# A change to a kernel

A Trainium2 kernel in raw Bass. Each change is traced through the code before it is run; then its result is given, and at the end why.

## The inputs

From the reference program:

~~~python
kernel_name = 'mk_conv_preact_d4_conv_nhwc256_0eda12'
~~~

The reference program's inputs, by name, type and shape:

~~~text
x: float32 [8, 32, 32, 256]
L0_conv_Wq: float32 [256, 256]
L0_conv_Wk: float32 [256, 256]
L0_conv_Wv: float32 [256, 256]
L0_conv_Wo: float32 [256, 256]
L0_conv_ln_g: float32 [32]
L0_conv_ln_b: float32 [32]
L1_conv_W_up: float32 [1024, 256]
L1_conv_conv_w: float32 [512, 1, 4]
L1_conv_conv_b: float32 [512]
L1_conv_Wq: float32 [128, 4, 4]
L1_conv_Wk: float32 [128, 4, 4]
L1_conv_Wv: float32 [128, 4, 4]
L1_conv_W_i: float32 [8, 1536]
L1_conv_b_i: float32 [8]
L1_conv_W_f: float32 [8, 1536]
L1_conv_b_f: float32 [8]
L1_conv_norm_w: float32 [512]
L1_conv_skip: float32 [512]
L1_conv_W_down: float32 [256, 512]
L2_conv_qkv_w: float32 [768, 256]
L2_conv_qkv_b: float32 [768]
L2_conv_proj_w: float32 [256, 256]
L2_conv_proj_b: float32 [256]
L2_conv_rpb: float32 [8, 13, 13]
L3_conv_w_qkv: float32 [768, 256]
L3_conv_w_qn: float32 [32]
L3_conv_w_kn: float32 [32]
L3_conv_w_wp: float32 [16, 256]
L3_conv_b_wp: float32 [16]
L3_conv_w_on: float32 [256]
L3_conv_w_out: float32 [256, 256]
~~~

## The kernel

This version passes the check below. Parts that the changes do not touch are left out, as marked.

~~~python
import concourse.bass as bass
from concourse import mybir
from contextlib import ExitStack
import numpy as np
F32 = mybir.dt.float32
BF16 = mybir.dt.bfloat16
ALU = mybir.AluOpType
ACT = mybir.ActivationFunctionType
AX = mybir.AxisListType
B, SIDE, C = 8, 32, 256
T = SIDE * SIDE
P = 128
NT = T // P
HALVES = C // P
ROWS = P // SIDE
NH = 8
HD = C // NH
BANK = 512
INNER = 512
DH = INNER // NH
IT = INNER // P
TAPS = 4
WIN = 7
NEG = -1.0e30
MASKW = (2 * (NT - 1) * ROWS + ROWS) * SIDE
class Layer:
    def __init__(self, nc, ctx, tag):
        self.nc, self.ctx, self.tag, self.sems = nc, ctx, tag, []
        self.ps = ctx.enter_context(nc.psum_tensor(tag + "_psum", [P, 8 * BANK], F32))
    def sb(self, name, shape, dt=F32):
        return self.ctx.enter_context(self.nc.sbuf_tensor(self.tag + "_" + name, shape, dt))
    def sem(self, name):
        s = self.ctx.enter_context(self.nc.semaphore(self.tag + "_" + name))
        self.sems.append(s)
        return s
# ... lines 36 to 43 left out
        self.sem, self.n = sem, 0
# ... lines 45 to 50 left out
def shape_constants():
# ... lines 52 to 54 left out
    part = np.arange(P)
    pr, pc = part // SIDE, part % SIDE
    half = 1.0 / 10000.0 ** np.linspace(0.0, 1.0, HD // 2)
# ... lines 58 to 75 left out
    row = 32 * (head // 2) + head % 2
# ... lines 77 to 83 left out
    c["strip_pick"] = np.kron(np.eye(IT), np.ones((32, 1))).astype(f)
    c["spread"] = np.zeros((P, P), f)
    c["head_sum"] = np.zeros((P, 32), f)
    c["head_ones"] = np.zeros((P, 2 * 32), f)
    for r in range(2):
        c["spread"][r::32, r * DH:(r + 1) * DH] = 1.0
# ... lines 90 to 105 stand in the diff
        q = 4 * t + np.arange(TILE)
        k = min(max(4 * t - WIN // 2, 0), SIDE - KEYS) + np.arange(KEYS)
        first = np.clip(q - WIN // 2, 0, SIDE - WIN)
        return k[None] - q[:, None] + WIN - 1, (k[None] >= first[:, None]) & (k[None] < first[:, None] + WIN)
    lines = [line(t) for t in (0, 3, BANDS - 1)]
    shape = (9, TILE, TILE, KEYS, KEYS)
# ... lines 112 to 117 left out
def groupnorm(nc, L, g, x_in, xn, bank, b, load=None):
    with nc.Block() as block:
        if load is not None:
            @block.sync
            def _(sp):
                sp.dma_start(x_in[:, :, :], load[b, :, :, :]).then_inc(g.loaded, 16)
        @block.vector
        def _(dve):
# ... lines 126 to 151 left out
        def _(pe):
# ... lines 153 to 156 left out
        def _(act):
# ... lines 158 to 175 left out
def load_all(nc, L, pairs):
    done = L.sem("weights")
    with nc.Block() as block:
        @block.sync
        def _(sp):
# ... lines 181 to 185 left out
        def _(act):
# ... lines 187 to 194 left out
    def __init__(self, L, parts=None):
# ... lines 196 to 245 left out
class Ring:
    def __init__(self, L, order, count, first, width):
        self.at = {name: n for n, name in enumerate(order)}
        self.ps, self.count, self.first, self.width = L.ps, count, first, width
        self.full = [L.sem(f"ring{s}_full") for s in range(count)]
        self.taken = [L.sem(f"ring{s}_taken") for s in range(count)]
    def where(self, name):
        n = self.at[name]
        return n % self.count, n // self.count
    def region(self, name):
        c0 = self.first + self.where(name)[0] * self.width
        return self.ps[:, c0:c0 + self.width]
# ... lines 258 to 269 left out
    def took(self, name):
        return self.taken[self.where(name)[0]]
# ... lines 272 to 314 left out
        src = ring.region(("gn", b))[:, 0:2 * HALVES].rearrange("p (h k) -> p h k", k=2)
# ... lines 316 to 328 left out
    def apply(self, nc, pool, xn, b, hf, s=slice(0, T)):
        return nc.gpsimd.tensor_scalar(xn[:, hf, s], self.x(b)[:, hf, s], self.negm[:, hf:hf + 1], self.rstd[:, hf:hf + 1],
                                       ALU.add, ALU.mult)
TILE = 4
KEYS = TILE + WIN - 1
NKEY = KEYS * KEYS
BANDS = SIDE // TILE
STEP = 4
STEPS = T // TILE ** 2 // STEP
# ... lines 338 to 354 left out
def layer0(nc, A, x, y, added):
    with ExitStack() as ctx:
        L = Layer(nc, ctx, "l0")
        PS = L.ps
        ring = Ring(L, layer0_order(), 3, 0, T)
        vstep, pstep = Chain(L.sem("vstep")), Chain(L.sem("pstep"))
# ... lines 361 to 380 left out
        O = L.sb("O", [P, HALVES, T])
# ... lines 382 to 432 left out
        with nc.Block() as block:
# ... lines 434 to 493 left out
                def scores(H, n):
                    N, g, m, J = quad(H, n)
                    if n == 0:
                        pe.wait_ge(rot_done, 2 * (H + 1))
                    for p in range(2):
                        name = ("s", N, p)
                        ring.may_fill(pe, name)
                        out = ring.region(name)
                        for a in range(2):
                            r = (2 * p + a) * HD
                            i = nc.tensor.matmul(out[:, a * BANK:(a + 1) * BANK], qk[r:r + HD, g, 1, J * P:(J + 1) * P],
                                                 qk[r:r + HD, g, 0, m * BANK:(m + 1) * BANK], start=True, stop=True)
                        i.then_inc(ring.filled(name), 1)
# ... lines 507 to 548 left out
            def _(dve):
# ... lines 550 to 554 left out
                def rotate(name):
                    H = name[1]
                    U = 2 * H + (name[0] == "k")
# ... lines 558 to 754 left out
CHUNKS = BANK // P
# ... lines 756 to 771 left out
        N = u * CHUNKS + t
# ... lines 773 to 778 left out
def layer1(nc, A, x, y, rows_c, rows_e):
    with ExitStack() as ctx:
        L = Layer(nc, ctx, "l1")
        PS = L.ps
        ring = Ring(L, layer1_order(), 3, 0, T)
        vstep, astep, pstep = Chain(L.sem("vstep")), Chain(L.sem("astep")), Chain(L.sem("pstep"))
# ... lines 785 to 810 left out
        O = [L.sb(f"O{s}", [P, IT, BANK]) for s in range(2)]
# ... lines 812 to 833 left out
        NV = CHUNKS * 2 * NH
# ... lines 835 to 848 left out
        folded, wq_ready, consts_ready = L.sem("folded"), L.sem("wq_ready"), L.sem("consts_ready")
        first_loaded, rest_loaded = L.sem("first_loaded"), L.sem("rest_loaded")
# ... lines 851 to 867 left out
        with nc.Block() as block:
# ... lines 869 to 943 left out
            def _(pe):
# ... lines 945 to 1011 left out
                def scores(N):
                    u, name = N // CHUNKS, ("s", N)
                    if N % CHUNKS == 0:
                        for p in range(2):
                            ring.is_taken(pe, ("q", u, p))
                    ring.may_fill(pe, name)
                    for h in range(NH):
                        r, i = (h % 2) * DH, h // 2
                        c0 = (h % 2) * BANK + i * P
                        m = nc.tensor.matmul(ring.region(name)[:, c0:c0 + P], xa[u % 3][r:r + DH, i, chunk(N)],
                                             qq[u % 2][r:r + DH, i, chunk(N)], start=True, stop=True)
                    m.then_inc(ring.filled(name), 1)
# ... lines 1024 to 1077 left out
                def fold():
                    G = 2 * NH
# ... lines 1080 to 1109 left out
            def _(dve):
# ... lines 1111 to 1174 left out
                def sums(N):
# ... lines 1176 to 1178 left out
                    if N < LAST:
                        if not last(N):
                            U = out[:, 0:IT * D2].rearrange("p (i d) -> p i d", d=D2)
# ... lines 1182 to 1232 left out
                def constants():
                    G = 2 * NH
# ... lines 1235 to 1282 left out
            def _(act):
# ... lines 1284 to 1363 left out
                def copy_out(N):
# ... lines 1365 to 1368 left out
                    bank = PS[:, (6 + N % 2) * BANK:(7 + N % 2) * BANK].rearrange("p (i n) -> p i n", n=P)
# ... lines 1370 to 1381 left out
                for u, t in layer1_steps():
# ... lines 1383 to 1410 left out
                    if t == 1 and u % 2 == 0 and u // 2 + 1 < B:
                        norm.root(nc, act, u // 2 + 1)
                        if u == -2:
                            act.wait_ge(folded, 1)
                            nc.scalar.activation(wq[:, :, :].rearrange("p i n -> p (i n)"), PS[:, 7 * BANK:8 * BANK], ACT.Copy,
                                                 scale=DH ** -0.5).then_inc(wq_ready, 1)
                            act.wait_ge(consts_ready, 1)
            @block.gpsimd
            def _(pool):
# ... lines 1420 to 1448 left out
                for u, t in layer1_steps():
# ... lines 1450 to 1457 left out
                    if t == 1:
                        if 0 <= n < UNITS:
                            row_args(n)
                        if b is not None:
                            apply(b)
                            if u == -2:
                                pool.wait_ge(consts_ready, 1)
# ... lines 1465 to 1472 left out
class Tiles:
    def __init__(self, L, keys, side, vimg, slots):
# ... lines 1475 to 1481 stand in the diff
        self.inv = L.sb("inv", [P, 4, STEP])
        self.pt = L.sb("PT", [P, 2, BANK])
        self.v = L.sb("V_windows", [P, slots, STEP, C])
        self.s_ready, self.l_ready, self.e_ready = L.sem("s_ready"), L.sem("l_ready"), L.sem("e_ready")
        self.inv_ready, self.p_ready = L.sem("inv_ready"), L.sem("p_ready")
        self.turned, self.pt_ready, self.weighed = L.sem("turned"), L.sem("pt_ready"), L.sem("weighed")
# ... lines 1488 to 1490 left out
    def start_row(self, t):
        return 4 * t if self.side > SIDE else min(max(4 * t - WIN // 2, 0), SIDE - KEYS)
# ... lines 1493 to 1515 stand in the diff
            pe.wait_ge(self.pt_ready, N - 1)
        for i in range(STEP):
            c0 = (2 + N % 2) * BANK + i * P
            m = nc.tensor.transpose(self.ps[0:NKEY, c0:c0 + P], self.logits[:, N % 4, i, :], self.ident[:, :])
        m.then_inc(self.turned, 1)
    def weigh(self, nc, pe, N):
        pe.wait_ge(self.pt_ready, N + 1)
        pe.wait_ge(self.v_loaded[N % self.slots], 16 * STEP * (N // self.slots + 1))
        if N % (STEPS // 2) == 0 and N > 0:
            pe.wait_ge(self.o_copied, HALVES * (N // (STEPS // 2)))
        for i in range(STEP):
            _, tr, tc = self.tile(N, i)
            for g in range(HALVES):
                for a in range(4):
                    h = 4 * g + a
                    out = self.ps[a * HD:(a + 1) * HD, (4 + g) * BANK:(5 + g) * BANK].rearrange("p (r c) -> p r c", c=SIDE)
# ... lines 1532 to 1538 stand in the diff
        if N >= 4:
            dve.wait_ge(self.turned, N - 3)
        for i in range(STEP):
            c0 = N % 2 * BANK + i * NKEY
            nc.vector.tensor_tensor_reduce(out=self.logits[:, N % 4, i, :], in0=self.ps[:, c0:c0 + NKEY], in1=adds(N, i),
                                           scale=-gain, scalar=3.0e38, op0=ALU.add, op1=ALU.min,
                                           accum_out=self.low[:, N % 4, i:i + 1]).then_inc(self.l_ready, 1)
    def invert(self, nc, dve, N):
        dve.wait_ge(self.e_ready, STEP * (N + 1))
        nc.vector.reciprocal(self.inv[:, N % 4, :], self.total[:, N % 4, :]).then_inc(self.inv_ready, 1)
    def copy_turned(self, nc, dve, N):
        dve.wait_ge(self.turned, N + 1)
        if N >= 2:
            dve.wait_ge(self.weighed, N - 1)
        nc.vector.tensor_copy(self.pt[0:NKEY, N % 2, :],
                              self.ps[0:NKEY, (2 + N % 2) * BANK:(3 + N % 2) * BANK]).then_inc(self.pt_ready, 1)
    def exps(self, nc, act, N):
        for i in range(STEP):
            act.wait_ge(self.l_ready, STEP * N + i + 1)
# ... lines 1558 to 1560 left out
    def scale(self, nc, pool, N):
# ... lines 1562 to 1565 left out
    def gather(self, sp, N):
        if N >= self.slots:
            sp.wait_ge(self.weighed, N - self.slots + 1)
        for i in range(STEP):
            b, tr, tc = self.tile(N, i)
            src = bass.AP(self.vimg[b % 2].tensor, (self.start_row(tr) * self.side + self.start_row(tc)) * C,
                          [[self.side * C, KEYS], [C, KEYS], [1, C]])
# ... lines 1573 to 1578 stand in the diff
    for b in range(B):
        for n in range(STEPS):
# ... lines 1581 to 1596 left out
def layer2(nc, A, x, y, vimg):
    with ExitStack() as ctx:
        L = Layer(nc, ctx, "l2")
        PS = L.ps
        ring = Ring(L, layer2_order(), 2, 6 * BANK, BANK)
        vstep, pstep = Chain(L.sem("vstep")), Chain(L.sem("pstep"))
        wqkv = L.sb("w_qkv", [P, HALVES, 3 * C])
# ... lines 1604 to 1611 stand in the diff
        vs = L.sb("V", [P, NT, C])
        OT = L.sb("OT", [P, HALVES, T])
        norm = Groups(L, xT)
# ... lines 1615 to 1621 stand in the diff
                def load(b):
                    sp.dma_start(norm.x(b)[:, :, :], x[b, :, :, :]).then_inc(norm.loaded[b % 3], 16)
# ... lines 1624 to 1633 left out
                sp.dma_start(wqkv[:, :, :], A["L2_WqkvT"].rearrange("(k p) n -> p k n", k=HALVES)).then_inc(first_loaded, 16)
                sp.dma_start(wo[:, :, :], A["L2_WprojT"].rearrange("(k p) n -> p k n", k=HALVES)).then_inc(rest_loaded, 16)
                sp.dma_start(bias[:, :, :].rearrange("p k n -> p (k n)"), A["L2_bias"]).then_inc(rest_loaded, 16)
                sp.dma_start(window[:, :, :].rearrange("p k n -> p (k n)"), A["window"]).then_inc(rest_loaded, 16)
# ... lines 1638 to 1644 left out
                for b in range(B):
                    for n in range(STEPS):
# ... lines 1647 to 1653 left out
                        M = b * STEPS + n + w.slots - 3
# ... lines 1655 to 1662 left out
            def _(pe):
# ... lines 1664 to 1670 left out
                def queries(b, half, g):
# ... lines 1672 to 1674 left out
                    for q in range(4):
                        for k in range(HALVES):
                            band = xn[:, k, (4 * half + q) * P:(4 * half + q + 1) * P]
# ... lines 1678 to 1681 left out
                def unit(name, m, half):
                    pe.wait_ge(xn_ready, 4 * name[1] + 2 * half + 2)
                    ring.may_fill(pe, name)
                    project(nc, ring.region(name), wqkv, xn, m, half * BANK, (half + 1) * BANK).then_inc(ring.filled(name), 1)
# ... lines 1686 to 1690 left out
                pe.wait_ge(first_loaded, 32)
                norm.average(nc, pe, ring, 0)
                for j in range(4):
                    values(0, j)
                for g in range(HALVES):
# ... lines 1696 to 1702 stand in the diff
                        if n % 8 == 0:
                            for g in range(HALVES):
                                ring.is_taken(pe, ("q", b, n // 8, g))
# ... lines 1706 to 1712 stand in the diff
                            norm.average(nc, pe, ring, b + 1)
                    if n in (3, 4) and 0 < b < B:
# ... lines 1715 to 1731 left out
            def _(dve):
                def to_image(b, u):
# ... lines 1734 to 1736 left out
                    nc.vector.tensor_scalar(keys[b % 2][:, g, half * BANK:(half + 1) * BANK], ring.region(name),
                                            qkv_b[:, HALVES + g:HALVES + g + 1], None, ALU.add).then_inc(ring.took(name), 1)
                def residual(b, half, m):
                    name = ("out", b, half, m)
                    ring.is_full(dve, name)
                    s = slice(half * BANK, (half + 1) * BANK)
                    nc.vector.scalar_tensor_tensor(norm.x(b)[:, m, s], ring.region(name), proj_b[:, m:m + 1],
# ... lines 1744 to 1754 stand in the diff
                for N in range(B * STEPS + 2):
                    b, n = N // STEPS, N % STEPS
# ... lines 1757 to 1774 left out
            @block.scalar
            def _(act):
# ... lines 1777 to 1787 stand in the diff
                    ring.is_full(act, name)
                    if b > 0:
                        act.wait_ge(w.v_stored, 64 * b)
                    nc.scalar.activation(vs[:, 2 * j:2 * j + 2, :].rearrange("p t c -> p (t c)"), ring.region(name),
                                         ACT.Copy).then_inc(ring.took(name), 1)
                def copy_out(H):
# ... lines 1794 to 1797 left out
                    for g in range(HALVES):
                        nc.scalar.activation(OT[:, g, half * BANK:(half + 1) * BANK], PS[:, (4 + g) * BANK:(5 + g) * BANK],
                                             ACT.Identity, bias=qkv_b[:, 2 * HALVES + g:2 * HALVES + g + 1]).then_inc(w.o_copied, 1)
                act.dma_start(norm.group_mean[:, :], A["group_mean"]).then_inc(first_loaded, 16)
# ... lines 1802 to 1813 stand in the diff
                    b, n = N // STEPS, N % STEPS
                    w.exps(nc, act, N)
# ... lines 1816 to 1829 left out
            @block.gpsimd
# ... lines 1831 to 1838 stand in the diff
                    apply(0, j)
                for N in range(B * STEPS + 1):
                    b, n = N // STEPS, N % STEPS
                    if N > 0:
                        w.scale(nc, pool, N - 1)
# ... lines 1844 to 1853 left out
IMAGE = SIDE + 2 * (WIN // 2)
SOFTS = 10
# ... lines 1856 to 1890 left out
def layer3(nc, A, x, out, vimg):
    with ExitStack() as ctx:
        L = Layer(nc, ctx, "l3")
        PS = L.ps
        order = layer3_order()
        ring = Ring(L, order, 2, 6 * BANK, BANK)
        silu_at = {name: n for n, name in enumerate(name for name in order if name[0] in ("v", "k", "q", "out"))}
        silu_names = list(silu_at)
# ... lines 1899 to 1913 stand in the diff
        keys = [L.sb(f"keys{s}", [P, HALVES, IMAGE * IMAGE]) for s in range(2)]
        sq_q = L.sb("silu_q", [P, 4, BANK])
        tanh = L.sb("tanh", [P, 2, BANK])
        square = L.sb("square", [P, 3, BANK])
        rec = L.sb("rec", [P, 4, BANK])
# ... lines 1919 to 1921 left out
        osq = L.sb("O_square", [P, HALVES, BANK])
        orec = L.sb("O_rec", [P, BANK])
        soft = L.sb("soft", [P, SOFTS, STEP * NKEY])
# ... lines 1925 to 1929 left out
        w = Tiles(L, keys, IMAGE, vimg, 5)
        wp_in = square[:, 0:2, 0:P]
        wp_out = rec[:, 0:2, 0:P].rearrange("p h (q t) -> p h q t", q=16)
        xn_ready, t_ready, sq_ready, r_ready = L.sem("xn_ready"), L.sem("t_ready"), L.sem("sq_ready"), L.sem("r_ready")
        k_done, q_done = L.sem("k_done"), L.sem("q_done")
        wp_tanh, wp_mult, wp_ready, wp_loaded, wp_used = (L.sem(n) for n in ("wp_tanh", "wp_mult", "wp_ready", "wp_loaded", "wp_used"))
# ... lines 1936 to 1943 stand in the diff
            @block.sync
            def _(sp):
# ... lines 1946 to 1953 left out
                def spread_args(b, half):
# ... lines 1955 to 1957 left out
                    for k in range(2):
                        for s in range(4):
                            t0, r0 = half * 32 + s * BANDS, 32 * s + k * NH
                            sp.dma_start(args[:, k, t0:t0 + BANDS], wp_out[r0:r0 + NH, half, :, :]).then_inc(wp_loaded, 16)
# ... lines 1962 to 1971 left out
                for s in range(2):
                    zeros = keys[1][:, :, :].rearrange("p g n -> p (g n)")
# ... lines 1974 to 1984 left out
                for b in range(B + 1):
                    for n in range(STEPS):
                        M = b * STEPS + n + w.slots - 3
# ... lines 1988 to 2003 left out
            def _(pe):
                def tile_order(name, stationary, half):
                    pe.wait_ge(xn_ready, 4 * (name[1] + 1))
                    ring.may_fill(pe, name)
                    rows = stationary[0].shape[-1]
                    for q in range(4):
                        for k in range(HALVES):
                            band = xn[:, k, (4 * half + q) * P:(4 * half + q + 1) * P]
                            i = nc.tensor.matmul(ring.region(name)[0:rows, q * P:(q + 1) * P], stationary[k],
                                                 band.rearrange("p (r t c) -> p t r c", r=TILE, c=TILE), start=(k == 0),
                                                 stop=(k == HALVES - 1))
                    i.then_inc(ring.filled(name), 1)
                def unit(name):
                    kind, b = name[0], name[1]
# ... lines 2018 to 2029 stand in the diff
                    elif kind == "v":
                        pe.wait_ge(xn_ready, 4 * (b + 1))
                        ring.may_fill(pe, name)
                        for t in range(2):
                            i = project_tokens(nc, ring.region(name)[:, t * C:(t + 1) * C], xn, wqkv[:, :, 2 * C:3 * C], 2 * name[2] + t)
                        i.then_inc(ring.filled(name), 1)
                    elif kind == "k":
# ... lines 2037 to 2039 left out
                        project(nc, ring.region(name), wqkv, xn, HALVES + g, half * BANK, (half + 1) * BANK).then_inc(ring.filled(name), 1)
# ... lines 2041 to 2060 left out
                def out_mean(b, half):
# ... lines 2062 to 2064 left out
                    for g in range(HALVES):
                        i = nc.tensor.matmul(ring.region(name), all_mean[:, :], osq[:, g, :], start=(g == 0), stop=(g == 1))
                    i.then_inc(ring.filled(name), 1)
                pe.wait_ge(first_loaded, 48)
                norm.average(nc, pe, ring, 0)
                for n in range(4, 11):
# ... lines 2071 to 2079 stand in the diff
                    b, n = step_of(N)
                    if b < B:
                        if n % 8 == 0:
# ... lines 2083 to 2089 stand in the diff
                            turn_values(b, 0, 1)
                            turn_values(b, 1, 0)
# ... lines 2092 to 2110 left out
            def _(dve):
                def silu(name):
                    kind, b = name[0], name[1]
                    if kind == "wp":
                        half = name[2]
# ... lines 2116 to 2123 stand in the diff
                    t = tanh[:, at % 2, :]
                    if kind == "v":
                        if b > 0:
                            dve.wait_ge(w.v_stored, 128 * b)
                        to = vs[:, 2 * name[2]:2 * name[2] + 2, :].rearrange("p t c -> p (t c)")
                    elif kind == "k":
                        g, half = name[2] % 2, name[2] // 2
                        image = keys[b % 2][:, g, :].rearrange("p (r c) -> p r c", c=IMAGE)
                        r0 = WIN // 2 + 16 * half
                        to = image[:, r0:r0 + 16, WIN // 2:WIN // 2 + SIDE]
                    elif kind == "q":
                        if b > 0:
                            dve.wait_ge(q_done, 4 * (b - 1) + 2 * name[2] + name[3] + 1)
                        to = sq_q[:, 2 * name[2] + name[3], :]
                    else:
                        if 4 * b + 2 * name[2] + name[3] >= 2:
                            dve.wait_ge(added, 4 * b + 2 * name[2] + name[3] - 1)
                        to = osq[:, name[3], :]
                    src = ring.region(name)
                    if kind == "k":
                        t = t.rearrange("p (r c) -> p r c", c=SIDE)
                        src = src.rearrange("p (r c) -> p r c", c=SIDE)
                    nc.vector.scalar_tensor_tensor(to, t, 1.0, src, ALU.add, ALU.mult).then_inc(ring.took(name), 1)
                    if kind == "out":
# ... lines 2148 to 2150 left out
                        nc.vector.scalar_tensor_tensor(norm.x(b)[:, m, s], osq[:, m, :], 0.5, norm.x(b)[:, m, s], ALU.mult,
                                                       ALU.add).then_inc(added, 1)
# ... lines 2153 to 2156 left out
                def scale_key(b, u):
                    g, half = u % 2, u // 2
                    dve.wait_ge(r_ready, 8 * b + u + 3)
                    r0 = WIN // 2 + 16 * half
# ... lines 2161 to 2163 left out
                def finish(b, half, g):
# ... lines 2165 to 2170 left out
                    nc.vector.tensor_tensor(OT[:, g, s], OT[:, g, s], VT[:, H % 3, g, :], ALU.add).then_inc(z_ready, 1)
                def scale_query(b, j):
                    u = number_of(j)
                    half, g = u // 2, u % 2
# ... lines 2175 to 2185 stand in the diff
                nc.vector.memset(keys[1][:, :, :], 0.0).then_inc(keys_cleared, 1)
                nc.vector.memset(eps4[:, :], 4e-6)
                nc.vector.memset(all_mean[:, :], 1.0 / C)
                nc.vector.memset(keys[0][:, :, :], 0.0)
# ... lines 2190 to 2202 stand in the diff
                        if u[0] != "out":
                            silu(unit_name(u, -1))
# ... lines 2205 to 2246 left out
            def _(act):
# ... lines 2248 to 2262 left out
                def wp_sigmoid(b, half):
                    act.wait_ge(wp_mult, 2 * b + half + 1)
                    nc.scalar.activation(wp_out[:, half, :, :].rearrange("p q t -> p t q"),
                                         wp_in[:, half, :].rearrange("p (t q) -> p t q", q=16), ACT.Tanh,
                                         scale=0.25).then_inc(wp_ready, 1)
# ... lines 2268 to 2270 left out
                def squares(b, j):
# ... lines 2272 to 2277 left out
                    to = square[:, j % 3, :]
                    if MEANS[j][0] == "k":
                        u = number_of(j)
                        r0 = WIN // 2 + 16 * (u // 2)
# ... lines 2282 to 2300 left out
                def copy_values(b, half, g):
# ... lines 2302 to 2306 left out
                    nc.scalar.activation(VT[:, H % 3, g, :], ring.region(name), ACT.Copy, scale=0.5).then_inc(ring.took(name), 1)
                def copy_out(b, half):
# ... lines 2309 to 2315 left out
                    for g in range(HALVES):
                        bank = PS[:, (4 + g) * BANK:(5 + g) * BANK]
                        nc.scalar.activation(OT[:, g, s], bank, ACT.Copy).then_inc(w.o_copied, 1)
                    for g in range(HALVES):
                        act.wait_ge(w.o_copied, 2 * H + g + 1)
                        nc.scalar.activation(osq[:, g, :], OT[:, g, s], ACT.Square).then_inc(o_squared, 1)
                def root_of_out(b, half):
# ... lines 2323 to 2327 left out
                    nc.scalar.activation(orec[:, :], ring.region(name), ACT.Ln, bias=eps4[:, :]).then_inc(ring.took(name), 1)
                    ring.is_taken(act, name)
                    nc.scalar.activation(orec[:, :], orec[:, :], ACT.Exp, scale=-0.5).then_inc(or_ready, 1)
# ... lines 2331 to 2338 stand in the diff
                act.dma_start(w.ident[:, :], A["ident"]).then_inc(rest_loaded, 16)
                act.dma_start(w_on[:, :], A["L3_w_on"]).then_inc(rest_loaded, 16)
                nc.scalar.preload_act_table_set("natural_log_exp_and_others")
                norm.root(nc, act, 0)
                act.wait_ge(consts_ready, 1)
# ... lines 2344 to 2402 left out
            def _(pool):
# ... lines 2404 to 2411 left out
                def soft_args(M):
                    if M >= SOFTS:
                        pool.wait_ge(w.l_ready, STEP * (M - SOFTS + 1))
                    for i in range(STEP):
                        b, tr, tc = w.tile(M, i)
                        t = tr * BANDS + tc
                        m = nc.gpsimd.tensor_scalar(soft[:, M % SOFTS, i * NKEY:(i + 1) * NKEY], dist[:, :],
                                                    sharp[:, b % 2, t:t + 1], border[:, b % 2, t:t + 1], ALU.mult, ALU.add)
                    m.then_inc(arg_ready, 1)
                def apply(b):
                    pool.wait_ge(norm.got_root, b + 1)
                    if b > 0:
# ... lines 2424 to 2432 stand in the diff
                pool.wait_ge(consts_ready, 1)
                for M in range(5):
                    soft_args(M)
# ... lines 2436 to 2451 left out
def build(nc, A):
    out = nc.dram_tensor("out", (B, P, HALVES, T), F32, kind="ExternalOutput").ap()
    rows_c, rows_e = ([nc.dram_tensor(f"{n}{s}", (NH, BANK), F32, kind="Internal").ap() for s in range(2)] for n in ("rows_c", "rows_e"))
# ... lines 2455 to 2462 left out
def kernel(**inputs):
# ... lines 2464 to 2469 left out
    arrays = {"x": i["x"].reshape(B, T, HALVES, P).transpose(0, 3, 2, 1)}
    for n in ("Wq", "Wk", "Wv", "Wo"):
        arrays[f"L0_{n}T"] = i[f"L0_conv_{n}"].T
    for n in ("ln_g", "ln_b"):
        arrays[f"L0_{n}"] = _np.tile(i[f"L0_conv_{n}"], P // HD)[:, None]
# ... lines 2475 to 2492 left out
    cols = _np.stack([i["L1_conv_conv_b"], i["L1_conv_skip"]])
    arrays["L1_cols"] = cols.reshape(2, IT, P).transpose(2, 0, 1).reshape(P, 2 * IT)
    arrays["L2_WqkvT"] = i["L2_conv_qkv_w"].T
    arrays["L2_WprojT"] = i["L2_conv_proj_w"].T
    arrays["L2_qkv_b"] = i["L2_conv_qkv_b"].reshape(3 * HALVES, P).T
    arrays["L2_proj_b"] = i["L2_conv_proj_b"].reshape(HALVES, P).T
# ... lines 2499 to 2509 stand in the diff
    arrays = {k: _np.ascontiguousarray(v) for k, v in arrays.items()}
    A = {k: nc.dram_tensor(k, v.shape, _mybir.dt.from_np(v.dtype), kind="ExternalInput").ap() for k, v in arrays.items()}
    build(nc, A)
    r = _run(nc, [arrays], core_ids=[0])
    return r.results[0]["out"].transpose(0, 3, 2, 1).reshape(B, SIDE, SIDE, C)
~~~

## The check

Each version is built for the chip and then run in the instruction-level simulator with its race detector on. The run must end, and the outputs must be finite and agree with the reference within bounds. A version can fail by a data race, a semaphore race, a deadlock, NaN or inf, wrong values, a read of memory that it has not written, or a refusal by the build. The simulator fills memory that was never written with NaN and refuses most reads of bytes that still belong to an earlier tile.

## Change 1, to the kernel above

~~~diff
--- before.py
+++ after.py
@@ -90,16 +90,18 @@
         c["head_sum"][r * DH:(r + 1) * DH, r] = 1.0 / DH
         c["head_ones"][:, r * 32 + r] = 1.0
     inside = neighbours()[2]
-    c["window"] = np.where(inside, 0.0, NEG).reshape(9, 16, NKEY)
-    c["window"] = np.tile(c["window"].transpose(1, 0, 2).reshape(16, 9 * NKEY), (NH, 1)).astype(f)
+    c["window"] = np.where(inside, 0.0, NEG).reshape(3, 3, 16, NKEY)[:, KIND_EDGE].reshape(12, 16, NKEY)
+    c["window"] = np.tile(c["window"].transpose(1, 0, 2).reshape(16, 12 * NKEY), (NH, 1)).astype(f)
+    c["pair"] = (part[:, None] // HD % 2 == np.arange(2)[None]).astype(f)
     q, k = np.arange(16), np.arange(NKEY)
     dr = (k // KEYS)[None] - (q // TILE)[:, None] - WIN // 2
     dc = (k % KEYS)[None] - (q % TILE)[:, None] - WIN // 2
     inside = (np.abs(dr) <= WIN // 2) & (np.abs(dc) <= WIN // 2)
     c["dist"] = np.tile(np.where(inside, np.sqrt(dr * dr + dc * dc), 0.0), (NH, 1)).astype(f)
     c["outside"] = np.tile(np.where(inside, 0.0, NEG), (1, STEP)).astype(f)
-    c["pick"] = np.zeros((P, 64), f)
-    c["pick"][q[:, None], (np.arange(4) * 16)[None] + q[:, None]] = 1.0
+    c["pick"] = np.zeros((P, 32), f)
+    for r in range(2):
+        c["pick"][64 * r + q[:, None], (np.arange(2) * 16)[None] + q[:, None]] = 1.0
     return c
 def neighbours():
     def line(t):
@@ -1475,7 +1477,7 @@
         self.ps, self.side, self.vimg, self.slots = L.ps, side, vimg, slots
         self.keys = keys
         self.ident = L.sb("ident", [P, P])
-        self.q = L.sb("q_blocks", [P, HALVES, T // 16, 64])
+        self.q = L.sb("q_blocks", [P, HALVES, T // 16, 32])
         self.logits = L.sb("logits", [P, 4, STEP, NKEY])
         self.low = L.sb("low", [P, 4, STEP])
         self.total = L.sb("total", [P, 4, STEP])
@@ -1493,23 +1495,32 @@
     def tile(self, N, i):
         n = N % STEPS
         return N // STEPS, n // 2, n % 2 * STEP + i
+    def place(self, N, h):
+        return h ^ 2 if N % 2 else h
+    def strip(self, N, s):
+        r = 64 * (s % 2 ^ N % 2)
+        return slice(r, r + 64), self.ps[32 * s:32 * s + 32, N % 2 * BANK:N % 2 * BANK + STEP * NKEY]
     def scores(self, nc, pe, N, add=None):
         b = N // STEPS
         if N >= 2:
-            pe.wait_ge(self.l_ready, STEP * (N - 1))
-        c0 = N % 2 * BANK
+            pe.wait_ge(self.l_ready, STEP * N)
         if add is not None:
-            for g in range(HALVES):
-                nc.tensor.matmul(self.ps[64 * g:64 * g + 64, c0:c0 + STEP * NKEY], add[0], add[1], start=True, stop=False)
+            for M in (N, N + 1):
+                for s in range(4):
+                    rows, out = self.strip(M, s)
+                    nc.tensor.matmul(out, add[0][rows, :], add[1][rows, :], start=True, stop=False)
         for i in range(STEP):
-            _, tr, tc = self.tile(N, i)
-            r0, k0 = self.start_row(tr), self.start_row(tc)
-            for g in range(HALVES):
-                image = self.keys[b % 2][:, g, :].rearrange("p (r c) -> p r c", c=self.side)
-                m = nc.tensor.matmul(self.ps[64 * g:64 * g + 64, c0 + i * NKEY:c0 + (i + 1) * NKEY],
-                                     self.q[:, g, tr * BANDS + tc, :], image[:, r0:r0 + KEYS, k0:k0 + KEYS],
-                                     start=add is None, stop=add is None or i == STEP - 1)
-        m.then_inc(self.s_ready, 1)
+            for M in (N, N + 1):
+                _, tr, tc = self.tile(M, i)
+                r0, k0 = self.start_row(tr), self.start_row(tc)
+                for s in range(4):
+                    rows, out = self.strip(M, s)
+                    image = self.keys[b % 2][rows, s // 2, :].rearrange("p (r c) -> p r c", c=self.side)
+                    m = nc.tensor.matmul(out[:, i * NKEY:(i + 1) * NKEY], self.q[rows, s // 2, tr * BANDS + tc, :],
+                                         image[:, r0:r0 + KEYS, k0:k0 + KEYS], start=add is None,
+                                         stop=add is None or i == STEP - 1)
+                if i == STEP - 1:
+                    m.then_inc(self.s_ready, 1)
     def turn(self, nc, pe, N):
         pe.wait_ge(self.p_ready, N + 1)
         if N >= 2:
@@ -1532,7 +1543,8 @@
                     r0 = tr % 4 * TILE
                     m = nc.tensor.matmul(out[:, r0:r0 + TILE, tc * TILE:(tc + 1) * TILE],
                                          self.v[0:NKEY, N % self.slots, i, h * HD:(h + 1) * HD],
-                                         self.pt[0:NKEY, N % 2, i * P + h * 16:i * P + (h + 1) * 16], start=True, stop=True)
+                                         self.pt[0:NKEY, N % 2, i * P + self.place(N, h) * 16:i * P + (self.place(N, h) + 1) * 16],
+                                         start=True, stop=True)
         m.then_inc(self.weighed, 1)
     def add_and_low(self, nc, dve, N, adds, gain):
         dve.wait_ge(self.s_ready, N + 1)
@@ -1573,6 +1585,9 @@
             sp.dma_start(self.v[0:NKEY, N % self.slots, i, :], src).then_inc(self.v_loaded[N % self.slots], 16)
 def edge(t):
     return 0 if t == 0 else 2 if t == BANDS - 1 else 1
+KIND_EDGE = [0, 1, 1, 2]
+def kind_of_column(t):
+    return 0 if t == 0 else 3 if t == BANDS - 1 else 1 + t // STEP
 def layer2_order():
     order = [("gn", 0)] + [("v", 0, j) for j in range(4)] + [("q", 0, 0, g) for g in range(HALVES)]
     order += [("k", 0, u) for u in range(4)]
@@ -1604,8 +1619,10 @@
         wo = L.sb("w_proj", [P, HALVES, C])
         qkv_b = L.sb("qkv_b", [P, 3 * HALVES])
         proj_b = L.sb("proj_b", [P, HALVES])
-        bias = L.sb("bias", [P, 9, NKEY])
-        window = L.sb("window", [P, 9, NKEY])
+        bias = L.sb("bias", [P, 12, NKEY])
+        window = L.sb("window", [P, 12, NKEY])
+        pair = L.sb("pair", [P, 2])
+        q_bias = L.sb("q_bias", [P, HALVES, 2])
         xT = [L.sb(f"xT{s}", [P, HALVES, T]) for s in range(3)]
         xn = L.sb("xn", [P, HALVES, T])
         keys = [L.sb(f"keys{s}", [P, HALVES, T]) for s in range(2)]
@@ -1615,7 +1632,7 @@
         w = Tiles(L, keys, SIDE, vimg, 8)
         xn_ready = L.sem("xn_ready")
         stored = L.sem("stored")
-        first_loaded, rest_loaded, bias_ready, q_cleared = (L.sem(n) for n in ("first_loaded", "rest_loaded", "bias_ready", "q_cleared"))
+        first_loaded, rest_loaded, bias_ready = (L.sem(n) for n in ("first_loaded", "rest_loaded", "bias_ready"))
         with nc.Block() as block:
             @block.sync
             def _(sp):
@@ -1696,7 +1713,7 @@
                     queries(0, 0, g)
                 for u in range(4):
                     unit(("k", 0, u), HALVES + u % 2, u // 2)
-                pe.wait_ge(rest_loaded, 96)
+                pe.wait_ge(rest_loaded, 112)
                 for N in range(B * STEPS + 3):
                     b, n = N // STEPS, N % STEPS
                     if b < B:
@@ -1706,7 +1723,8 @@
                         if n == 0:
                             for u in range(4):
                                 ring.is_taken(pe, ("k", b, u))
-                        w.scores(nc, pe, N)
+                        if n % 2 == 0:
+                            w.scores(nc, pe, N)
                         if n < 2:
                             queries(b, 1, n)
                         if n == 1 and b + 1 < B:
@@ -1744,11 +1762,14 @@
                                                    norm.x(b)[:, m, s], ALU.add, ALU.add).then_inc(ring.took(name), 1)
                 def table(N, i):
                     _, tr, tc = w.tile(N, i)
-                    return bias[:, 3 * edge(tr) + edge(tc), :]
+                    return bias[:, 4 * edge(tr) + kind_of_column(tc), :]
                 norm.moments(nc, dve, vstep, 0)
                 norm.collect(nc, dve, ring, 0)
-                dve.wait_ge(rest_loaded, 96)
-                nc.vector.tensor_scalar(qkv_b[:, 0:HALVES], qkv_b[:, 0:HALVES], HD ** -0.5, None, ALU.mult).then_inc(bias_ready, 1)
+                dve.wait_ge(rest_loaded, 112)
+                vstep(dve, nc.vector.tensor_scalar(pair[:, :], pair[:, :], HD ** -0.5, None, ALU.mult))
+                for g in range(HALVES):
+                    i = nc.vector.tensor_scalar(q_bias[:, g, :], pair[:, :], qkv_b[:, g:g + 1], None, ALU.mult)
+                i.then_inc(bias_ready, 1)
                 vstep(dve, nc.vector.tensor_tensor(bias[:, :, :], bias[:, :, :], window[:, :, :], ALU.add))
                 for u in range(4):
                     to_image(0, u)
@@ -1777,11 +1798,10 @@
                 def to_blocks(b, half, g):
                     name = ("q", b, half, g)
                     ring.is_full(act, name)
-                    for a in range(4):
-                        r = slice(a * HD, (a + 1) * HD)
-                        to = w.q[r, g, half * 32:(half + 1) * 32, a * 16:(a + 1) * 16]
-                        i = nc.scalar.activation(to, ring.region(name)[r, :].rearrange("p (t q) -> p t q", q=16), ACT.Identity,
-                                                 bias=qkv_b[r, g:g + 1], scale=HD ** -0.5)
+                    for j in range(2):
+                        to = w.q[:, g, half * 32:(half + 1) * 32, j * 16:(j + 1) * 16]
+                        i = nc.scalar.activation(to, ring.region(name).rearrange("p (t q) -> p t q", q=16), ACT.Identity,
+                                                 bias=q_bias[:, g, j:j + 1], scale=pair[:, j:j + 1])
                     i.then_inc(ring.took(name), 1)
                 def values(b, j):
                     name = ("v", b, j)
@@ -1802,12 +1822,12 @@
                 act.dma_start(w.ident[:, :], A["ident"]).then_inc(rest_loaded, 16)
                 act.dma_start(qkv_b[:, :], A["L2_qkv_b"]).then_inc(rest_loaded, 16)
                 act.dma_start(proj_b[:, :], A["L2_proj_b"]).then_inc(rest_loaded, 16)
+                act.dma_start(pair[:, :], A["pair"]).then_inc(rest_loaded, 16)
                 nc.scalar.preload_act_table_set("natural_log_exp_and_others")
                 norm.root(nc, act, 0)
                 for j in range(4):
                     values(0, j)
                 act.wait_ge(bias_ready, 1)
-                act.wait_ge(q_cleared, 1)
                 for g in range(HALVES):
                     to_blocks(0, 0, g)
                 for N in range(B * STEPS):
@@ -1831,8 +1851,6 @@
             def _(pool):
                 def apply(b, j):
                     norm.apply(nc, pool, xn, b, j % 2, slice(j // 2 * BANK, (j // 2 + 1) * BANK)).then_inc(xn_ready, 1)
-                nc.gpsimd.memset(w.q[:, :, :, :], 0.0).then_inc(q_cleared, 1)
-                pool.wait_ge(q_cleared, 1)
                 norm.variance(nc, pool, pstep, ring, 0)
                 pool.wait_ge(norm.got_root, 1)
                 for j in range(4):
@@ -1899,15 +1917,16 @@
         vstep, astep, pstep = Chain(L.sem("vstep")), Chain(L.sem("astep")), Chain(L.sem("pstep"))
         wqkv = L.sb("w_qkv", [P, HALVES, 3 * C])
         wo = L.sb("w_out", [P, HALVES, C])
-        wwp = L.sb("w_wp", [P, HALVES, 32])
-        b_wp = L.sb("b_wp", [P, 1])
+        wwp = L.sb("w_wp", [P, HALVES, 64])
+        b_wp = L.sb("b_wp", [P, 2])
+        pair = L.sb("pair", [P, 2])
         w_on = L.sb("w_on", [P, HALVES])
         w_qk = L.sb("w_qk", [P, 2])
         head_mean = L.sb("head_mean", [P, P])
         all_mean = L.sb("all_mean", [P, P])
         dist = L.sb("dist", [P, NKEY])
         outside = L.sb("outside", [P, STEP * NKEY], BF16)
-        pick = L.sb("pick", [P, 64], BF16)
+        pick = L.sb("pick", [P, 32], BF16)
         eps4 = L.sb("eps4", [P, 1])
         xT = [L.sb(f"xT{s}", [P, HALVES, T]) for s in range(3)]
         xn = L.sb("xn", [P, HALVES, T])
@@ -1936,8 +1955,8 @@
         arg_ready, soft_ready = L.sem("arg_ready"), L.sem("soft_ready")
         o_squared, or_ready, z_ready, added = L.sem("o_squared"), L.sem("or_ready"), L.sem("z_ready"), L.sem("added")
         stored, cleared = L.sem("stored"), L.sem("cleared")
-        first_loaded, rest_loaded, keys_cleared, consts_ready, q_cleared = (L.sem(n) for n in (
-            "first_loaded", "rest_loaded", "keys_cleared", "consts_ready", "q_cleared"))
+        first_loaded, rest_loaded, keys_cleared, consts_ready = (L.sem(n) for n in (
+            "first_loaded", "rest_loaded", "keys_cleared", "consts_ready"))
         def step_of(n):
             return n // STEPS, n % STEPS
         with nc.Block() as block:
@@ -2018,12 +2037,13 @@
                     if kind == "wp":
                         pe.wait_ge(xn_ready, 4 * (b + 1))
                         ring.may_fill(pe, name)
-                        for k in range(HALVES):
-                            for q in range(4):
-                                band = xn[:, k, (4 * name[2] + q) * P:(4 * name[2] + q + 1) * P]
-                                i = nc.tensor.matmul(ring.region(name)[32 * q:32 * q + 32, 0:P], wwp[:, k, :],
-                                                     band.rearrange("p (r t c) -> p t r c", r=TILE, c=TILE), start=(k == 0),
-                                                     stop=(k == HALVES - 1))
+                        for e in range(2):
+                            for k in range(HALVES):
+                                for q in range(4):
+                                    band = xn[:, k, (4 * name[2] + q) * P:(4 * name[2] + q + 1) * P]
+                                    band = band.rearrange("p (r e t c) -> p e t r c", r=TILE, e=2, c=TILE)[:, e]
+                                    to = ring.region(name)[32 * q:32 * q + 32, e * 64:(e + 1) * 64]
+                                    i = nc.tensor.matmul(to, wwp[:, k, 32 * e:32 * e + 32], band, start=(k == 0), stop=(k == HALVES - 1))
                         i.then_inc(ring.filled(name), 1)
                     elif kind == "q":
                         tile_order(name, [wqkv[:, k, name[3] * P:(name[3] + 1) * P] for k in range(HALVES)], name[2])
@@ -2071,9 +2091,8 @@
                     for u in layer3_units(n):
                         if u[0] != "out":
                             unit(unit_name(u, -1))
-                pe.wait_ge(rest_loaded, 144)
+                pe.wait_ge(rest_loaded, 176)
                 pe.wait_ge(consts_ready, 1)
-                pe.wait_ge(q_cleared, 1)
                 for j in range(8):
                     mean(0, j)
                 for N in range(B * STEPS + 10):
@@ -2083,7 +2102,8 @@
                             pe.wait_ge(q_done, 4 * b + n // 4 + 2)
                         if n == 0:
                             pe.wait_ge(k_done, 4 * (b + 1))
-                        w.scores(nc, pe, N, (pick[:, :], outside[:, :]))
+                        if n % 2 == 0:
+                            w.scores(nc, pe, N, (pick[:, :], outside[:, :]))
                         if n == 0:
                             turn_values(b, 0, 0)
                         if n == 1:
@@ -2116,8 +2136,10 @@
                         ring.is_full(dve, name)
                         if b > 0:
                             ring.is_full(dve, ("mean", b - 1, 7))
-                        nc.vector.tensor_scalar(wp_in[:, half, :], ring.region(name)[:, 0:P], b_wp[:, 0:1], None,
-                                                ALU.add).then_inc(ring.took(name), 1)
+                        for e in range(2):
+                            c = slice(e * 64, (e + 1) * 64)
+                            i = nc.vector.tensor_scalar(wp_in[:, half, c], ring.region(name)[:, c], b_wp[:, e:e + 1], None, ALU.add)
+                        i.then_inc(ring.took(name), 1)
                         return
                     at = silu_at[name]
                     dve.wait_ge(t_ready, at + 1)
@@ -2175,11 +2197,10 @@
                     dve.wait_ge(r_ready, 8 * b + j + 1)
                     if b > 0:
                         dve.wait_ge(w.s_ready, STEPS * (b - 1) + STEPS // 2 * (half + 1))
-                    for a in range(4):
-                        r = slice(a * HD, (a + 1) * HD)
-                        i = nc.vector.tensor_tensor(w.q[r, g, half * 32:(half + 1) * 32, a * 16:(a + 1) * 16],
-                                                    sq_q[r, u, :].rearrange("p (t q) -> p t q", q=16),
-                                                    rec[r, j % 4, :].rearrange("p (t q) -> p t q", q=16), ALU.mult)
+                    for a in range(2):
+                        i = nc.vector.scalar_tensor_tensor(w.q[:, g, half * 32:(half + 1) * 32, a * 16:(a + 1) * 16],
+                                                           sq_q[:, u, :].rearrange("p (t q) -> p t q", q=16), pair[:, a:a + 1],
+                                                           rec[:, j % 4, :].rearrange("p (t q) -> p t q", q=16), ALU.mult, ALU.mult)
                     i.then_inc(q_done, 1)
                 def adds(N, i):
                     return soft[:, N % SOFTS, i * NKEY:(i + 1) * NKEY]
@@ -2190,13 +2211,13 @@
                 vstep(dve, nc.vector.memset(outside[:, :], 0.0))
                 norm.moments(nc, dve, vstep, 0)
                 norm.collect(nc, dve, ring, 0)
-                dve.wait_ge(rest_loaded, 144)
-                nc.vector.tensor_copy(outside[0:16, :], soft[0:16, 0, :])
-                nc.vector.tensor_copy(pick[:, :], osq[:, 0, 0:64])
+                dve.wait_ge(rest_loaded, 176)
+                for r in range(2):
+                    nc.vector.tensor_copy(outside[64 * r:64 * r + 16, :], soft[64 * r:64 * r + 16, 0, :])
+                nc.vector.tensor_copy(pick[:, :], osq[:, 0, 0:32])
                 nc.vector.scalar_tensor_tensor(w_qk[:, 0:1], w_qk[:, 0:1], HD ** -0.5 / GAIN, w_qk[:, 1:2], ALU.mult,
                                                ALU.mult).then_inc(consts_ready, 1)
                 dve.wait_ge(consts_ready, 1)
-                dve.wait_ge(q_cleared, 1)
                 dve.wait_ge(cleared, 32)
                 for n in range(4, 11):
                     for u in layer3_units(n):
@@ -2331,8 +2352,10 @@
                 act.dma_start(norm.group_mean[:, :], A["group_mean"]).then_inc(first_loaded, 16)
                 act.dma_start(wwp[:, :, :], A["L3_WwpT"].rearrange("(k p) n -> p k n", k=HALVES)).then_inc(first_loaded, 16)
                 act.dma_start(b_wp[:, :], A["L3_b_wp"]).then_inc(rest_loaded, 16)
-                act.dma_start(soft[0:16, 0, :], A["outside"]).then_inc(rest_loaded, 16)
-                act.dma_start(osq[:, 0, 0:64], A["pick"]).then_inc(rest_loaded, 16)
+                for r in range(2):
+                    act.dma_start(soft[64 * r:64 * r + 16, 0, :], A["outside"]).then_inc(rest_loaded, 16)
+                act.dma_start(osq[:, 0, 0:32], A["pick"]).then_inc(rest_loaded, 16)
+                act.dma_start(pair[:, :], A["pair"]).then_inc(rest_loaded, 16)
                 act.dma_start(w_qk[:, :], A["L3_w_qk"]).then_inc(rest_loaded, 16)
                 act.dma_start(dist[:, :], A["dist"]).then_inc(rest_loaded, 16)
                 act.dma_start(head_mean[:, :], A["head_mean"]).then_inc(rest_loaded, 16)
@@ -2424,9 +2447,6 @@
                         ring.is_full(pool, ("q", b - 1, 1, 1))
                     for j in range(4):
                         norm.apply(nc, pool, xn, b, j % 2, slice(j // 2 * BANK, (j // 2 + 1) * BANK)).then_inc(xn_ready, 1)
-                pool.wait_ge(keys_cleared, 1)
-                nc.gpsimd.memset(w.q[:, :, :, :], 0.0).then_inc(q_cleared, 1)
-                pool.wait_ge(q_cleared, 1)
                 norm.variance(nc, pool, pstep, ring, 0)
                 apply(0)
                 affine(0)
@@ -2499,11 +2519,15 @@
     dr, dc, inside = neighbours()
     rpb = _np.pad(i["L2_conv_rpb"], ((0, 0), (0, 1), (0, 1)))
     rpb = rpb[:, _np.where(inside, dr, 2 * WIN - 1), _np.where(inside, dc, 2 * WIN - 1)]
-    arrays["L2_bias"] = rpb.transpose(0, 2, 1, 3).reshape(P, 9 * NKEY)
+    rpb = rpb.reshape(NH, 3, 3, 16, NKEY)[:, :, KIND_EDGE]
+    for k in (2, 3):
+        rpb[:, :, k] = rpb[_np.arange(NH) ^ 2, :, k]
+    arrays["L2_bias"] = rpb.reshape(NH, 12, 16, NKEY).transpose(0, 2, 1, 3).reshape(P, 12 * NKEY)
     arrays["L3_WqkvT"] = i["L3_conv_w_qkv"].T
     arrays["L3_WoutT"] = i["L3_conv_w_out"].T
-    arrays["L3_WwpT"] = _np.pad(i["L3_conv_w_wp"].T, ((0, 0), (0, 32 - 2 * NH)))
-    arrays["L3_b_wp"] = _np.tile(_np.pad(i["L3_conv_b_wp"], (0, 32 - 2 * NH)), 4)[:, None]
+    turned = _np.arange(2 * NH) ^ 2
+    arrays["L3_WwpT"] = _np.concatenate([_np.pad(i["L3_conv_w_wp"][o].T, ((0, 0), (0, 32 - 2 * NH))) for o in (slice(None), turned)], 1)
+    arrays["L3_b_wp"] = _np.stack([_np.tile(_np.pad(i["L3_conv_b_wp"][o], (0, 32 - 2 * NH)), 4) for o in (slice(None), turned)], 1)
     arrays["L3_w_on"] = i["L3_conv_w_on"].reshape(HALVES, P).T
     arrays["L3_w_qk"] = _np.stack([_np.tile(i["L3_conv_w_qn"], P // HD), _np.tile(i["L3_conv_w_kn"], P // HD)], 1)
     arrays.update(shape_constants())
~~~

### Trace

1. Inventory, in diff order.
- `shape_constants`: `window` 9 to 12 kinds; new `pair` [128,2]; `pick` [128,32] with ones at rows 0-15 and 64-79.
- `Tiles`: `q_blocks` last dim 64 to 32; new `place` and `strip`; `scores` covers steps N and N+1 in PSUM banks 0 and 1, waits `l_ready` 4N, increments `s_ready` twice; `weigh` reads `pt` at `place`.
- `kind_of_column`, `KIND_EDGE`.
- layer2: `bias`/`window` 12 wide, `pair`, `q_bias`, `q_cleared` removed, `rest_loaded` 96 to 112, scores on even n, `to_blocks` with pointer scale.
- layer3: `wwp` 64 columns, `b_wp` [P,2], `pair`, `pick` 32, `rest_loaded` 144 to 176, `q_cleared` removed, wp units in two halves, `scale_query` in two ops, `outside` staged twice.
- host: `L2_bias`, `L3_WwpT`, `L3_b_wp` permuted by ^2.

2. Head placement. `w.q[:, g, t, 16j+q]` holds head rows whose `p//32%2` equals j, zero elsewhere. For N even, strip s reads rows from 64*(s%2), group s//2, so block j is head 4*(s//2)+2*(s%2)+j = 2s+j, at partitions 16*(2s+j). For N odd the row bit flips, so the block 2s+j holds head (2s+j)^2. `place` returns h^2 on odd N, and `weigh` reads that block. N%2 equals n%2 because STEPS = 1024//16//4 = 16. The two sides match.

3. Are the layer2 tables permuted for the right tiles? `tc = n%2*4+i`: odd steps have tc 4..7, kinds 2,2,2,3; even steps kinds 0,1,1,1. The host permutes exactly k in (2, 3). `rpb[_np.arange(NH) ^ 2, :, k]` mixes an array, a slice and an integer, so the indexed dim goes first: (8,3,16,100), the shape of `rpb[:, :, k]`. The result reshapes to (8,12,16,100) and transposes to 128 rows of 1200. `4 * edge(tr) + kind_of_column(tc)` agrees with the (3,4) order, and `window` with `[:, KIND_EDGE]` has the same order.

4. Layer3 wp. The band of 128 tokens splits as (r=4, e=2, t=4, c=4); each e writes 64 columns at e*64, so column = tile*16+q as before. e=1 is tc 4..7, the odd steps, and uses `wwp[:, k, 32:64]`, the turned weights. `_np.arange(16) ^ 2` keeps bit 3, matching `r0 = 32 * s + k * NH` in `spread_args`. Does e=1's `start=(k == 0)` destroy e=0? The Trainium skill's PSUM page says such a start clears written bits over bank and quadrant, not data; e=0's k=1 matmuls are already issued, so nothing accumulates there afterwards. `b_wp[:, e:e+1]` comes from a stack on axis 1, [128,2].

5. `scores` in PSUM. Layer2: every matmul starts fresh on its own 100 columns. Layer3: the eight add matmuls start each quadrant of both banks over 400 columns, then i=0..3 accumulate with start False. No second start hits a bank and quadrant mid-group. `pick` rows 64r+q and `outside` rows 64r..64r+15 give `outside[q]` to partitions 16j+q from either row half; the other rows are zero by the memset and by `np.zeros`.

6. Can row tiles collide? In one bank, strips 0 and 1 come from row tiles 0 and 64 but land in quadrants 0 and 1. The same quadrant from the other row tile is M+1's strip, in the other bank: `64 * (s % 2 ^ N % 2)` together with `N % 2 * BANK`. The PSUM page measures the error for different row tiles in one bank and quadrant; it also quotes a vendor warning for one bank generally. Column tiles here are disjoint, which that vendor text permits. This stays the less certain access. K=64 rows start at 0 or 64 and outputs at 0/32/64/96, all legal positions.

7. Bank reuse. At even N >= 2, `wait_ge(self.l_ready, STEP * N)` means all four reads of steps N-2 and N-1 finished: at N=2, 8. So banks 0 and 1 are free. Step N's `s_ready` is on its strip 3, i=3; matmuls complete in order, so DVE reads bank N%2 while only bank (N+1)%2 is still written. At the last pair, N=126, the wait is 504, given by steps 0..125.

8. Does the tighter wait hang? Scores at N need `add_and_low(N-1)`, which needs `s_ready` N, supplied at iteration N-2, and `turned` N-4, that is `turn(N-5)`. With loop lengths +3 on PE and +2 on DVE, layer2's turn fits a lag of two, so `turn(N-5)` precedes. DVE's other waits inside its loop are left out; the printed lines give no dependency on PE at iteration N or later.

9. Q coverage. Pair (6,7) stays in half 0 and (8,9) in half 1; `("q", b, n // 8, g)` and `q_done` waits stand at n=0 and 8, both even. Image b is common to a pair as 16 is even.

10. Overwriting q: layer3 waits `STEPS * (b - 1) + STEPS // 2 * (half + 1)`, for b=1, half=0: 8, reached by step 7 at pair 6. Layer2's `queries(b, 1, n)` follow in PE order the earlier image's scores, and ACT waits for their fill.

11. With the memset gone, is any q byte unwritten? Layer2 writes all 128 partitions for g, half, j in 2x2x2, 32 tiles x 16 columns each: all 64x32. Layer3's a in range(2) does likewise. No zero fill is needed.

12. Constants. Layer2 loads: wo, bias, window, ident, qkv_b, proj_b, pair = 7x16 = 112. `vstep` closes the scaling of `pair` before `q_bias` reads it; `bias_ready` on the second op covers ACT, whose pointer scale and bias are permitted operands. `scale*x+bias` gives pair*HD**-0.5*(x+b), as intended. Layer3 adds one outside and one pair to nine: 176. `soft` staging is read before `consts_ready`, which pool awaits before `soft_args`.

13. Removed waits. Pool's `keys_cleared` wait stood ahead of the removed memset only; keys are written by DVE, after its own memsets and its own `consts_ready` wait, and PE still waits `k_done` and `consts_ready`. DVE keeps `cleared` 32.

14. Operands and space. The new `scalar_tensor_tensor` has SBUF inputs all starting at partition 0. Space falls: `q_blocks` loses 16384 bytes per partition, tables add 2400.

15. Forecast. No fault follows from printed lines. The riskiest access is the two row tiles writing one bank in different quadrants; next comes the tightened `l_ready` wait, closed by `s_ready` for N+1 being given a step early. A pass is expected.

Verdict before the run: it passes the check (chance of passing: 82 in 100).

### Result

The version passed the check. It also gave the right result on a Trainium2 chip.

## Why change 1 passed

A near version failed with a data race:

~~~text
PsumBankConflict: PSUM bank conflict (core 0): DVE READ(l2_psum) and the earlier PE WRITE(l2_psum) both use PSUM bank 0, partitions 0-31, and nothing orders them: the earlier instruction is PE instruction #7298 and engine DVE is only synchronized with PE instructions through #7289.
Prior Instruction I-19911 :  PE Matmult out=[dt.float32@l2_psum_set+200:[[4096, 32], [1, 100]]] in=[dt.float32@l2_keys0_set+13:[[2048, 64], [32, 10], [1, 10]], dt.float32@l2_q_blocks_set+128:[[4096, 64], [1, 32]]] start_tensor_calc=True stop_tensor_calc=True tile_size=(64, 32) tile_position=(0, 0) 
[cut]
~~~

From that version to this one (the hunks that bear on the fault; 9 others are left out):

~~~diff
--- before.py
+++ after.py
@@ -1496,29 +1496,30 @@
         n = N % STEPS
         return N // STEPS, n // 2, n % 2 * STEP + i
-    def columns(self, N, i):
-        c0 = i % 2 * BANK + N % 2 * 2 * NKEY + i // 2 * NKEY
-        return slice(c0, c0 + NKEY)
-    def place(self, i, h):
-        return h ^ 2 if i % 2 else h
+    def place(self, N, h):
+        return h ^ 2 if N % 2 else h
+    def strip(self, N, s):
+        r = 64 * (s % 2 ^ N % 2)
+        return slice(r, r + 64), self.ps[32 * s:32 * s + 32, N % 2 * BANK:N % 2 * BANK + STEP * NKEY]
     def scores(self, nc, pe, N, add=None):
         b = N // STEPS
         if N >= 2:
-            pe.wait_ge(self.l_ready, STEP * (N - 1))
+            pe.wait_ge(self.l_ready, STEP * N)
         if add is not None:
-            for bank in range(2):
-                c0 = bank * BANK + N % 2 * 2 * NKEY
+            for M in (N, N + 1):
                 for s in range(4):
-                    rows = slice(64 * (s % 2 ^ bank), 64 * (s % 2 ^ bank) + 64)
-                    nc.tensor.matmul(self.ps[32 * s:32 * s + 32, c0:c0 + 2 * NKEY], add[0][rows, :], add[1][rows, :],
-                                     start=True, stop=False)
+                    rows, out = self.strip(M, s)
+                    nc.tensor.matmul(out, add[0][rows, :], add[1][rows, :], start=True, stop=False)
         for i in range(STEP):
-            _, tr, tc = self.tile(N, i)
-            r0, k0 = self.start_row(tr), self.start_row(tc)
-            for s in range(4):
-                rows = slice(64 * (s % 2 ^ i % 2), 64 * (s % 2 ^ i % 2) + 64)
-                image = self.keys[b % 2][rows, s // 2, :].rearrange("p (r c) -> p r c", c=self.side)
-                m = nc.tensor.matmul(self.ps[32 * s:32 * s + 32, self.columns(N, i)], self.q[rows, s // 2, tr * BANDS + tc, :],
-                                     image[:, r0:r0 + KEYS, k0:k0 + KEYS], start=add is None, stop=add is None or i >= 2)
-        m.then_inc(self.s_ready, 1)
+            for M in (N, N + 1):
+                _, tr, tc = self.tile(M, i)
+                r0, k0 = self.start_row(tr), self.start_row(tc)
+                for s in range(4):
+                    rows, out = self.strip(M, s)
+                    image = self.keys[b % 2][rows, s // 2, :].rearrange("p (r c) -> p r c", c=self.side)
+                    m = nc.tensor.matmul(out[:, i * NKEY:(i + 1) * NKEY], self.q[rows, s // 2, tr * BANDS + tc, :],
+                                         image[:, r0:r0 + KEYS, k0:k0 + KEYS], start=add is None,
+                                         stop=add is None or i == STEP - 1)
+                if i == STEP - 1:
+                    m.then_inc(self.s_ready, 1)
     def turn(self, nc, pe, N):
         pe.wait_ge(self.p_ready, N + 1)
@@ -1551,5 +1552,6 @@
             dve.wait_ge(self.turned, N - 3)
         for i in range(STEP):
-            nc.vector.tensor_tensor_reduce(out=self.logits[:, N % 4, i, :], in0=self.ps[:, self.columns(N, i)], in1=adds(N, i),
+            c0 = N % 2 * BANK + i * NKEY
+            nc.vector.tensor_tensor_reduce(out=self.logits[:, N % 4, i, :], in0=self.ps[:, c0:c0 + NKEY], in1=adds(N, i),
                                            scale=-gain, scalar=3.0e38, op0=ALU.add, op1=ALU.min,
                                            accum_out=self.low[:, N % 4, i:i + 1]).then_inc(self.l_ready, 1)
@@ -1722,5 +1724,6 @@
                             for u in range(4):
                                 ring.is_taken(pe, ("k", b, u))
-                        w.scores(nc, pe, N)
+                        if n % 2 == 0:
+                            w.scores(nc, pe, N)
                         if n < 2:
                             queries(b, 1, n)
~~~

Two deciding facts. DVE may not read a PSUM bank and quadrant that PE is writing (the message; the PSUM page of the Trainium skill says the chip raises an error there). Strips from different row tiles may not share one either without synchronization between them.

The near version chose the bank by `i % 2`, so every step used both banks, and waited only for `STEP * (N - 1)`, at step 1 not at all (`if N >= 2`). PE could thus write step N while DVE still read step N-1 from the same bank. The message fits: output +200 and `tile_position=(0, 0)` are bank 0, quadrant 0, odd step; key offset 13 and q offset 128 are tile 4, the first of step 1. DVE was ordered only through #7289. The likely reader is `add_and_low` of the step before, since the eight matmuls of `queries` lie between #7289 and #7298.

Here `strip` puts a whole step in bank `N % 2`, and the pair is issued after `pe.wait_ge(self.l_ready, STEP * N)`, when both earlier steps have been read. Step N's `s_ready` comes after its own last matmul, and the four that follow write only bank `(N + 1) % 2`. With the parity swap `s % 2 ^ N % 2`, the two steps of a pair use opposite row tiles in one quadrant, and the bank `N % 2` keeps those apart: each bank and quadrant has one row tile per pair.

The trace in hindsight. The forecast was right. Steps 6 and 7 decided it: parity selects the bank, and the wait of 4N frees both banks before a pair is written (8 at N=2, 504 at N=126). Step 8 rested partly on left-out lines: the lag of `turn` in layer2 and DVE's other waits are not printed; the run settles that no hang follows. Step 6 left open whether two row tiles may write one bank in different quadrants; the checker accepted it and the chip gave the right result.

To carry over. When matmul outputs are redistributed over PSUM banks to run row tiles side by side, check for each bank and quadrant which row tiles write it and whether the wait before the write covers every pending read of that bank, not merely of those columns.
